# A change to a kernel

A Trainium2 kernel in raw Bass. Each change is traced through the code before it is run; then its result is given, and at the end why.

## The inputs

From the reference program:

~~~python
kernel_name = 'mk_gps_d1_gnn_r8_17e58e'
~~~

The reference program's inputs, by name, type and shape:

~~~text
x: float32 [1250, 512]
src: int32 [21250]
dst: int32 [21250]
edge_weight: float32 [21250]
L0_gnn_Wm: float32 [512, 256]
L0_gnn_bm: float32 [256]
L0_gnn_W1: float32 [512, 128]
L0_gnn_b1: float32 [128]
L0_gnn_gamma: float32 [128]
L0_gnn_beta: float32 [128]
L0_gnn_W2: float32 [128, 512]
L0_gnn_b2: float32 [512]
L0_mix_Wq: float32 [512, 512]
L0_mix_bq: float32 [512]
L0_mix_Wk: float32 [512, 512]
L0_mix_bk: float32 [512]
L0_mix_Wv: float32 [512, 512]
L0_mix_bv: float32 [512]
L0_mix_Wp: float32 [512, 512]
L0_mix_bp: float32 [512]
L0_ffn_Ws: float32 [512, 8]
L0_ffn_bs: float32 [8]
L0_ffn_W1: float32 [8, 512, 256]
L0_ffn_b1: float32 [8, 256]
L0_ffn_W2: float32 [8, 256, 512]
L0_ffn_b2: float32 [8, 512]
~~~

## The kernel

This version passes the check below. Parts that the changes do not touch are left out, as marked.

~~~python
from contextlib import ExitStack
import numpy as np
import concourse.bass as bass
import concourse.mybir as mybir
F32 = mybir.dt.float32
I32 = mybir.dt.int32
F16 = mybir.dt.float16
F32R = mybir.dt.float32r
ALU = mybir.AluOpType
ACT = mybir.ActivationFunctionType
X = mybir.AxisListType.X
N, D, NE = 1250, 512, 21250
TP, NT = 125, 10
KD = D // 128
H, DH = 8, 64
MD, GH = D // 2, D // 4
E, F = 8, 256
KF = F // 128
EC = NE // TP
CH = 128
NC = (N + E * (CH - 1)) // CH
RING = 8
PADID = 2000
W_ROW = D + 4
R_P, R_RS, R_NM = D, D + 1, D + 2
LN_EPS = 1e-5
WIN = 250
NW = N // WIN
AW = WIN + 1
# ... lines 30 to 45 stand in the diff
HALVES, HW = {}, 0
for _n, _w in (("ones", TP), ("before", TP), ("strip", 2 * (NG + 1)), ("upto", NG)):
    HALVES[_n] = (HW, _w)
    HW += _w
BIAS, BW = {}, 0
for _n, _w in (("q", D), ("k", D), ("p", D), ("g2", D), ("s", E), ("m", MD)):
    BIAS[_n] = (BW, _w)
    BW += _w
BIAS1, BIAS2 = BIAS["p"][0], BIAS["m"][0]
SMALL, SW = {}, 0
for _n, _w in (("gamma", 1), ("beta", 1), ("g1", 1), ("b1", KF * E), ("ws", KD * E), ("w2g", D)):
    SMALL[_n] = (SW, _w)
    SW += _w
FOLD, FW = {}, 0
for _n, _w in (("wmt", 2 * D), ("w1g", KD * GH), ("bm", 2)):
    FOLD[_n] = (FW, _w)
    FW += _w
REGION = 41184
WN = 3 * D
WP = WN + MD
LOTS = [(2 * i, min(2 * i + 2, NG)) for i in range((NG + 1) // 2)]
def build(nc, x, edge_src, edge_dst, edge_w, consts, halves, biases, small, fold, wqkv, wp, bvt, w1f, w2f, b2f, out):
    with ExitStack() as ctx:
        def sb(name, shape, dt=F32):
            return ctx.enter_context(nc.sbuf_tensor(name, shape, dt))
        def sem(name):
            return ctx.enter_context(nc.semaphore(name))
        slots = nc.dram_tensor("slots", [SLOTS, RW], F32).ap()
        x1_rows = nc.dram_tensor("x1_rows", [N, W_ROW], F32).ap()
# ... lines 75 to 78 left out
        rec_all = sb("rec", [128, NT * D])
        rec = rec_all[0:TP, :].rearrange("p (t n) -> p t n", t=NT)
        bv_col = sb("bv_col", [128, KD])
        xn = sb("xn", [TP, 2, D])
        def const(name):
            a, w = CONSTS[name]
            return cst[:, a:a + w]
        def half(name):
            a, w = HALVES[name]
            return hlf[:, a:a + w]
        def bias(name):
            a, w = BIAS[name]
            return bia[0:TP, a:a + w]
        def little(name):
# ... lines 93 to 98 stand in the diff
        w_raw = place("w_raw", 0, [128, KD, WN])
        w_hi = place("w_hi", 6144, [128, KD, WP], F32R)
        w_lo = place("w_lo", 13312, [128, KD, WP], F32R)
        q_sb = place("q_sb", 20480, [TP, NT, D])
        k_sb = place("k_sb", 25600, [TP, 2, D])
# ... lines 104 to 108 left out
        wp_raw = place("wp_raw", 32216, [128, KD, D])
        wp_hi = place("wp_hi", 34264, [128, KD, D], F32R)
        wp_lo = place("wp_lo", 36312, [128, KD, D], F32R)
        qT = place("qT", 0, [128, KD, N])
        ao = k_sb
        E0 = 34264
        hot = place("hot", E0, [TP, EC, NB], F16)
        record = place("record", E0 + 4256, [TP, EC, RW])
        src_i = place("src_i", E0 + 4936, [TP, EC], I32)
        dst_i = place("dst_i", E0 + 5112, [TP, EC], I32)
        wraw = place("wraw", E0 + 5288, [TP, EC])
        s_hi = place("s_hi", E0 + 5464, [TP, EC], I32)
        d_hi = place("d_hi", E0 + 5640, [TP, EC], I32)
        bucket = place("bucket", E0 + 5816, [TP, EC])
# ... lines 123 to 141 stand in the diff
        w2_lo = place("w2_lo", 8192, [128, KF, E * D], F32R)
        b2_sb = place("b2_sb", 16384, [128, E * D])
        row_hot = place("row_hot", 25136, [TP, NT, CH], F16)
        chunk_tag = place("chunk_tag", 25776, [TP, NT, NC], F16)
        rec_c = rec_all[:, 0:RING * W_ROW].rearrange("p (r n) -> p r n", r=RING)
        h_sb = place("h_sb", 25864, [128, 2, F])
        hT = place("hT", 26376, [128, 2, KF, CH])
        hT_hi = place("hT_hi", 26888, [128, 2, KF, CH], F32R)
        hT_lo = place("hT_lo", 27400, [128, 2, KF, CH], F32R)
# ... lines 151 to 155 left out
        xs = place("xs", 29656, [128, 2, D])
        xsT = place("xsT", 30680, [128, 2, KD, CH])
        y_sb = place("y_sb", 31704, [128, 2, D])
        o_sb = place("o_sb", 32728, [128, 2, D])
# ... lines 160 to 165 left out
        hmax = sb("hmax", [TP, 2, H])
        hsum = sb("hsum", [TP, 2, H])
        hrec = sb("hrec", [TP, 2, H])
        ctxd = sb("ctxd", [128, 4, 130])
        rden = sb("rden", [TP, 2, 2, 2])
# ... lines 171 to 179 stand in the diff
        valid = sb("valid", [TP, NT])
        oh16 = sb("oh16", [TP, NT, E], F16)
        best = sb("best", [TP, NT])
        lmax = sb("lmax", [TP, NT])
        psm = sb("psm", [TP, NT])
        cnt_i = sb("cnt_i", [TP, 2, E], I32)
        cnt = sb("cnt", [TP, 4, E])
        pos_i = sb("pos_i", [TP, NT], I32)
        ownf = sb("ownf", [1, NC])
        own_i = sb("own_i", [1, NC], I32)
        posf = sb("posf", [TP, 2, NT])
        rc_i = sb("rc_i", [TP, 2, NT], I32)
# ... lines 192 to 206 stand in the diff
            return bank[3 + w][:, 0:WIN]
        def upd_at(t):
            return bank[2 + t % 2][0:TP, :]
        def x2_at(t):
            return bank[4 + t % 2]
        def piece(a, i):
            half = E * D // 2
            return a[:, i // 2, i % 2 * half:(i % 2 + 1) * half]
        w1g = fld[:, FOLD["w1g"][0]:FOLD["w1g"][0] + KD * GH].rearrange("p (a k n) -> p a k n", a=2, k=2)
        wmt = fld[:, 0:2 * D].rearrange("p (k n) -> p k n", k=2)
        bm_col = fld[:, FOLD["bm"][0]:FOLD["bm"][0] + 2]
        ld_const, ld_half, ld_edge, ld_w, ld_bias, ld_small, ld_fold = (
            sem("ld_const"), sem("ld_half"), sem("ld_edge"), sem("ld_w"), sem("ld_bias"), sem("ld_small"),
            sem("ld_fold"))
        ld_x = [sem("ld_x0"), sem("ld_x1")]
        ld_wp, ld_w1, ld_b2, ld_bias2 = sem("ld_wp"), sem("ld_w1"), sem("ld_b2"), sem("ld_bias2")
        ld_wk = [sem(f"ld_wk{k}") for k in range(KD)]
        ld_w2k = [sem(f"ld_w2k{i}") for i in range(4)]
        ld_rec = [sem(f"ld_rec{r}") for r in range(RING)]
        ld_got = sem("ld_got")
        slot_zero, slot_st, x1_st = sem("slot_zero"), sem("slot_st"), sem("x1_st")
        out_st = [sem("out_st0"), sem("out_st1")]
        zeros_set, top_col, top_row, top_val, top_bc, top_sb, w_exp = (
            sem("zeros_set"), sem("top_col"), sem("top_row"), sem("top_val"), sem("top_bc"), sem("top_sb"), sem("w_exp"))
        hot_ok, count_ps, count_ok, total_ps, first_ok, own_ok, own_ps, at_ok = (
            sem("hot_ok"), sem("count_ps"), sem("count_ok"), sem("total_ps"), sem("first_ok"), sem("own_ok"),
            sem("own_ps"), sem("at_ok"))
        pre_ps, pick_ok, lot_ok = sem("pre_ps"), sem("pick_ok"), sem("lot_ok")
        fold_ps, fold_hi, fold_ok, foldb_ok = sem("fold_ps"), sem("fold_hi"), sem("fold_ok"), sem("foldb_ok")
        w_hi_ok, w_lo_ok, xT_lo_ok, wp_hi_ok, wp_lo_ok, aoT_lo_ok = (
            sem("w_hi_ok"), sem("w_lo_ok"), sem("xT_lo_ok"), sem("wp_hi_ok"), sem("wp_lo_ok"), sem("aoT_lo_ok"))
        stat_ok, var_ok, std_ok, xn_ok, xT_ps, xT_ok = (
            sem("stat_ok"), sem("var_ok"), sem("std_ok"), sem("xn_ok"), sem("xT_ps"), sem("xT_ok"))
        q_ps, k_ps, v_ps, m_ps = sem("q_ps"), sem("k_ps"), sem("v_ps"), sem("m_ps")
        q_got, k_got, v_ok, m_ok = sem("q_got"), sem("k_got"), sem("v_ok"), sem("m_ok")
        shifted, exp_ok, soft_ok, qT_ps, qT_ok, ctx_ps, ctx_ok, ctx_ok1, ctxd_zero = (
            sem("shifted"), sem("exp_ok"), sem("soft_ok"), sem("qT_ps"), sem("qT_ok"), sem("ctx_ps"), sem("ctx_ok"),
            sem("ctx_ok1"), sem("ctxd_zero"))
# ... lines 245 to 252 stand in the diff
            sem("hid_ps"), sem("hidc_ok"), sem("hn_ps"), sem("hvar_ok"), sem("hstd_ok"), sem("hn_ok"), sem("hT_ps"),
            sem("hidT_ok"), sem("upd_ps"), sem("upd_ok"), sem("relu_ok"), sem("x1_ok"))
        var2_ok, std2_ok, x2_ok, x2T_ps, x2T_ok, log_ps, log_ok, lexp_ok, oh_ok, rank_ps = (
            sem("var2_ok"), sem("std2_ok"), sem("x2_ok"), sem("x2T_ps"), sem("x2T_ok"), sem("log_ps"),
            sem("log_ok"), sem("lexp_ok"), sem("oh_ok"), sem("rank_ps"))
        fac_ok, fac_st, tab_ok, ctab_ps, id_ok, exp_of = (
            sem("fac_ok"), sem("fac_st"), sem("tab_ok"), sem("ctab_ps"), sem("id_ok"), sem("exp_of"))
        w2_hi_ok, w2_lo_ok, w2_lo_ok0, hT_hi_ok, hT_lo_ok = (
            sem("w2_hi_ok"), sem("w2_lo_ok"), sem("w2_lo_ok0"), sem("hT_hi_ok"), sem("hT_lo_ok"))
        xs_ok, xsT_ps, xsT_ok, h_ps, h_ok, hc_ps, gelu_ok, y_ps, y_ok, o_ok = (
            sem("xs_ok"), sem("xsT_ps"), sem("xsT_ok"), sem("h_ps"), sem("h_ok"), sem("hc_ps"), sem("gelu_ok"),
            sem("y_ps"), sem("y_ok"), sem("o_ok"))
        v_step = sem("v_step")
# ... lines 266 to 276 left out
        block = ctx.enter_context(nc.Block())
        @block.sync
        def _(sp):
            def edges(v):
                return v.rearrange("(p c) -> p c", p=TP)
            split(sp, lambda a, b: src_i[a:b], lambda a, b: edges(edge_src)[a:b], ld_edge)
            split(sp, lambda a, b: dst_i[a:b], lambda a, b: edges(edge_dst)[a:b], ld_edge)
            split(sp, lambda a, b: wraw[a:b], lambda a, b: edges(edge_w)[a:b], ld_w)
# ... lines 285 to 292 stand in the diff
                split(sp, lambda a, b: rec[a:b, t0:t0 + 5, :], lambda a, b: xv[a:b, t0:t0 + 5, :], ld_x[h])
            sp.dma_start(fld[:, :], fold).then_inc(ld_fold, 16)
            for k in range(KD):
                sp.dma_start(w_raw[:, k, :], wqkv[:, k, :]).then_inc(ld_wk[k], 16)
            sp.dma_start(bia[:, 0:BIAS1], biases[0:BIAS1].partition_broadcast(128)).then_inc(ld_bias, 16)
            sp.dma_start(wp_raw[:, :, :], wp).then_inc(ld_wp, 16)
            sp.dma_start(bv_col[:, :], bvt).then_inc(ld_wp, 16)
            sp.dma_start(bia[:, BIAS1:BIAS2], biases[BIAS1:BIAS2].partition_broadcast(128)).then_inc(ld_bias2, 16)
            sp.dma_start(sml[:, :], small).then_inc(ld_small, 16)
            sp.wait_ge(mix_ps, NT)
            sp.wait_ge(slot_st, 16 * EC)
            sp.dma_start(got[:, :, :], slots.rearrange("(p c) k -> p c k", p=128)).then_inc(ld_got, 16)
            sp.dma_start(w1_sb[0][:, :, :], w1f[:, 0:KD // 2, :]).then_inc(ld_w1, 16)
            sp.wait_ge(hid_ps, NW)
            for i in range(4):
                sp.dma_start(piece(w2_raw, i), piece(w2f, i)).then_inc(ld_w2k[i], 16)
            sp.dma_start(w1_sb[1][:, :, :], w1f[:, KD // 2:KD, :]).then_inc(ld_w1, 16)
            sp.dma_start(b2_sb[:, :], b2f.partition_broadcast(128)).then_inc(ld_b2, 16)
            for t in range(NT):
                sp.wait_ge(x1_ok, t + 1)
                split(sp, lambda a, b: x1_rows[t * TP + a:t * TP + b, 0:D], lambda a, b: rec[a:b, t, :], x1_st)
            sp.wait_ge(fac_ok, 1)
            sp.dma_start(x1_rows.rearrange("(t p) n -> p t n", p=TP)[:, :, D:W_ROW],
                         factors[:, :, :]).then_inc(fac_st, 16)
        @block.gpsimd
        def _(pool):
            pool.memset(zeros[:, :], 0.0).then_inc(zeros_set, 1)
            pool.wait_ge(slot_zero, 16)
            pool.wait_ge(w_exp, 1)
            for g in range(NG):
                if g == 0 or lot_of[g] != lot_of[g - 1]:
                    pool.wait_ge(lot_ok, lot_of[g] + 1)
# ... lines 325 to 343 stand in the diff
                pool.tensor_tensor(rec[:, t, :], rec[:, t, :], upd[:, t % 2, :], ALU.add).then_inc(x1_ok, 1)
            pool.wait_ge(w2_hi_ok, 1)
            pool.tensor_tensor(piece(w2_lo, 0), piece(w2_raw, 0), piece(w2_hi, 0), ALU.subtract).then_inc(w2_lo_ok0, 1)
            pool.wait_ge(x1_st, 32 * NT)
            pool.wait_ge(fac_st, 16)
            pool.wait_ge(id_ok, 1)
            def gather(c):
                if c >= RING:
                    pool.wait_ge(o_ok, c - RING + 1)
                pool.indirect_dma_start(rec_c[:, c % RING, :], None, x1_rows,
                                        bass.IndirectOffsetOnAxis(ap=get_i[:, c:c + 1], axis=0)
# ... lines 355 to 357 left out
            for c in range(NC):
                pool.wait_ge(o_ok, c + 1)
                pool.indirect_dma_start(out, bass.IndirectOffsetOnAxis(ap=out_i[:, c:c + 1], axis=0),
                                        o_sb[:, c % 2, :], None, bounds_check=N - 1,
# ... lines 362 to 367 left out
        def _(pe):
# ... lines 369 to 371 left out
            pe.transpose(bank[3][0:1, 0:TP], top[:, 0:1], ident[0:TP, 0:TP]).then_inc(top_row, 1)
# ... lines 373 to 380 left out
            pe.matmul(bank[4][0:TP, 0:1], ones[0:1, 0:TP], top[0:1, 2:3], start=True, stop=True).then_inc(top_bc, 1)
# ... lines 382 to 384 left out
            def prefix(g):
# ... lines 386 to 389 left out
                pe.matmul(p3, half("before")[0:TP, :], hg, start=True, stop=False, skip_group_check=True)
                for s in range(1, GC):
                    pe.matmul(p3[:, s:GC, :], half("ones")[0:TP, :], hg[:, 0:GC - s, :], start=False, stop=False,
                              skip_group_check=True)
                if g == 0:
                    pe.wait_ge(first_ok, 1)
                pe.matmul(p3, half("upto")[0:NG + 1, g:g + 1].to_broadcast([NG + 1, TP]),
                          counts[:, :].unsqueeze(1).to_broadcast([NG + 1, GC, NB]), start=False, stop=True,
                          skip_group_check=True).then_inc(pre_ps, 1)
# ... lines 399 to 401 left out
            for m in range(KD):
                for k in range(2):
                    mm = pe.matmul(bank[(5, 7)[m // 2]][:, m % 2 * MD:(m % 2 + 1) * MD].rearrange("p (a n) -> p a n", a=2),
                                   wmt[:, k, m * 128:(m + 1) * 128], w1g[:, :, k, :],
                                   start=(k == 0 and m % 2 == 0), stop=(k == 1), skip_group_check=True)
            mm.then_inc(fold_ps, 1)
            pe.wait_ge(top_sb, 1)
            for k in range(2):
                mm = pe.matmul(bank[4][0:TP, 0:MD].rearrange("p (a n) -> p a n", a=2),
                               bm_col[:, k:k + 1].to_broadcast([128, TP]), w1g[:, :, k, :],
# ... lines 412 to 420 stand in the diff
                    pe.wait_ge(xT_lo_ok, t)
                    if t >= 3:
                        pe.wait_ge(qT_ok, t - 2)
                for k in range(KD):
                    mm = pe.transpose(bank[0][:, k * TP:(k + 1) * TP], xn[:, t % 2, k * 128:(k + 1) * 128],
                                      ident[0:TP, 0:TP])
# ... lines 427 to 433 left out
            def project(t):
                pe.wait_ge(xT_ok, t + 1)
                pe.wait_ge(xT_lo_ok, t + 1)
                if t == 0:
                    pe.wait_ge(w_hi_ok, KD)
                    pe.wait_ge(w_lo_ok, KD)
                    pe.wait_ge(at_ok, 1)
# ... lines 441 to 455 left out
            def context(t):
# ... lines 457 to 466 left out
                for k in range(KD):
                    kk = k_sb[:, r, k * 128:(k + 1) * 128]
                    first, last = t == 0 and k == 0, t == NT - 1
                    mm = pe.matmul(ctx_at(k), kk, v_sb[:, r, k, :], start=first or (t == 0 and k == 3), stop=last,
                                   skip_group_check=True)
# ... lines 472 to 497 left out
            def ao_turn(t):
                pe.wait_ge(ao_ok, t + 1)
                if t == 1:
                    pe.wait_ge(row_ok, 1)
# ... lines 502 to 507 left out
            def mix_out(t):
                pe.wait_ge(aoT_ok, t + 1)
                if t >= 2:
                    pe.wait_ge(mix_ok, t - 1)
# ... lines 512 to 524 left out
            for t in range(NT):
                if t + 2 < NT:
                    attend(t + 2)
                if t + 1 < NT:
                    ao_turn(t + 1)
# ... lines 530 to 544 stand in the diff
                if n >= 3:
                    m = n - 3
                    pe.wait_ge(turn_a if m % 2 == 0 else turn_v, m // 2 + 1)
                for j in range(lo, hi):
                    mm = pe.transpose(turn_at(n)[0:TP, (j - lo) * TP:(j - lo + 1) * TP],
                                      adjw[:, t, j // 2, j % 2 * TP:(j % 2 + 1) * TP], ident[0:TP, 0:TP])
                mm.then_inc(turn_ps, 1)
            def inward(t):
                for w in range(NW):
# ... lines 554 to 560 stand in the diff
                    adj_turn(t, part_)
                inward(t)
            ws = little("ws").rearrange("p (k e) -> p k e", k=KD)
            def outward(w, half_):
                for j in range(5 * half_, 5 * half_ + 5):
                    mm = pe.matmul(hid_at(w), msg[:, j, 0:GH], adjT[:, j, w * WIN:(w + 1) * WIN], start=False,
                                   stop=(j == NT - 1), skip_group_check=True)
                if half_ == 1:
                    mm.then_inc(hid_ps, 1)
            def hid_turn(w):
# ... lines 571 to 573 left out
                for i in range(2):
                    mm = pe.transpose(bank[0][0:TP, i * GH:(i + 1) * GH], hidc[:, w % 2, i * TP:(i + 1) * TP], ident)
                mm.then_inc(hn_ps, 1)
            def hid_back(w):
# ... lines 578 to 580 left out
                for i in range(2):
                    mm = pe.transpose(bank[1][:, i * TP:(i + 1) * TP], hid[:, w % 2, i, :], ident[0:TP, 0:TP])
# ... lines 583 to 597 left out
            def route(t):
                pe.wait_ge(x2T_ok, t + 1)
                pe.wait_ge(hidT_ok, min(t // 2 + 3, NW))
# ... lines 601 to 686 left out
        def _(dve):
            steps = [0]
            def own_step(ins):
                ins.then_inc(v_step, 1)
                steps[0] += 1
                dve.wait_ge(v_step, steps[0])
# ... lines 693 to 697 left out
            dve.scalar_tensor_tensor(bucket[:, :], s_hi[:, :], float(NW), d_hi[:, :], ALU.mult, ALU.add)
            dve.scalar_tensor_tensor(record[:, :, 0], s_hi[:, :], -float(TP), src_i[:, :], ALU.mult, ALU.add)
            dve.scalar_tensor_tensor(record[:, :, 1], d_hi[:, :], -float(WIN), dst_i[:, :], ALU.mult, ALU.add)
            dve.wait_ge(ld_w, 32)
            own_step(dve.tensor_reduce(top[:, 0:1], wraw[:, :], X, ALU.max))
# ... lines 703 to 705 left out
            for i in range(4):
                a, b = 4 * GC * i, (4 * GC * (i + 1) if i < 3 else EC)
                dve.tensor_tensor(hot[:, a:b, :], const("buck")[0:TP, :].unsqueeze(1).to_broadcast([TP, b - a, NB]),
                                  bucket[:, a:b].unsqueeze(2).to_broadcast([TP, b - a, NB]),
                                  ALU.is_equal).then_inc(hot_ok, 1)
                if i == 0:
                    dve.wait_ge(top_row, 1)
                    own_step(dve.tensor_reduce(top[0:1, 1:2], bank[3][0:1, 0:TP], X, ALU.max))
                    dve.tensor_scalar(top[0:1, 2:3], top[0:1, 1:2], 0.0, -1.0, ALU.max, ALU.mult).then_inc(top_val, 1)
            dve.wait_ge(count_ps, 1)
            with nc.allow_low_precision(reason="whole numbers up to GC * TP, exact in float16"):
                dve.tensor_reduce(counts[:, :], bank[2][0:NG + 1, 0:GC * NB].rearrange("p (c b) -> p b c", c=GC), X,
                                  ALU.add).then_inc(count_ok, 1)
            dve.memset(prs[:, 2, :], 0.0)
# ... lines 720 to 732 stand in the diff
                                           hot[:, g * GC:(g + 1) * GC, :], ALU.mult))
                with nc.allow_low_precision(reason="whole numbers below SLOTS, one of them not zero"):
                    dve.tensor_reduce(slot_i[:, g * GC:(g + 1) * GC], picked[:, :, :], X, ALU.add).then_inc(pick_ok, 1)
                dve.wait_ge(pick_ok, g + 1)
            def finish_lot(i):
                g0, g1 = LOTS[i]
                a, b = g0 * GC, g1 * GC
                own_step(dve.tensor_scalar(s_hi[:, a:b], slot_i[:, a:b], CH.bit_length() - 1, None,
                                           ALU.logical_shift_right))
# ... lines 742 to 753 stand in the diff
                    dve.wait_ge(ld_x[t // 5], 32)
                dve.bn_stats(stat[:, t, :], rec[:, t, 0:D]).then_inc(stat_ok, 1)
            def norm_var(t):
                dve.wait_ge(stat_ok, t + 1)
                dve.bn_aggr(mv[:, t, :], stat[:, t, :]).then_inc(var_ok, 1)
            for t in range(NT + 1):
                if t < NT:
                    norm_stats(t)
                if t >= 1:
                    norm_var(t - 1)
# ... lines 764 to 771 stand in the diff
            for i in range(2):
                dve.wait_ge(fold_hi, i + 1)
                dve.tensor_tensor(w_lo[:, 2 * i:2 * i + 2, WN:WP], bank[(5, 7)[i]][:, :].rearrange("p (k n) -> p k n", k=2),
                                  w_hi[:, 2 * i:2 * i + 2, WN:WP], ALU.subtract).then_inc(fold_ok, 1)
            dve.wait_ge(std_ok, 1)
            own_step(dve.reciprocal(rstd[:, :], std[:, :]))
            def norm(t):
                if t >= 2:
                    dve.wait_ge(xT_ps, t - 1)
                dve.tensor_scalar(xn[:, t % 2, :], rec[:, t, 0:D], mv[:, t, 0:1], rstd[:, t:t + 1],
                                  ALU.subtract, ALU.mult).then_inc(xn_ok, 1)
            def xT_split(t):
                dve.wait_ge(xT_ok, t + 1)
                dve.tensor_tensor(xT_lo[:, t % 2, :, :], bank[0][:, 0:KD * TP].rearrange("p (k n) -> p k n", k=KD),
                                  xT_hi[:, t % 2, :, :], ALU.subtract).then_inc(xT_lo_ok, 1)
# ... lines 787 to 793 left out
            for t in range(NT):
# ... lines 795 to 798 left out
                def shift(i, b, a, ps, got_):
                    dve.wait_ge(ps, t + 1)
                    dve.tensor_tensor(a, bank[3 + i][0:TP, :], bias(b), ALU.add).then_inc(got_, 1)
                    dve.wait_ge(got_, t + 1)
                    own_step(dve.tensor_reduce(hmax[:, i, :], heads[i], X, ALU.max))
                    dve.tensor_tensor(heads[i], heads[i], hmax[:, i, :].unsqueeze(2).to_broadcast([TP, H, DH]),
                                      ALU.subtract).then_inc(shifted, 1)
# ... lines 806 to 819 left out
                dve.tensor_tensor(msg[:, t, :], bank[6][0:TP, 0:MD], bias("m"), ALU.add).then_inc(m_ok, 1)
# ... lines 821 to 827 left out
            for k in range(KD):
                dve.tensor_tensor(wp_lo[:, k, :], wp_raw[:, k, :], wp_hi[:, k, :], ALU.subtract).then_inc(wp_lo_ok, 1)
            dve.wait_ge(ctx_ps, NT)
            ctx_copies(dve.tensor_copy, 0).then_inc(ctx_ok, 1)
            def aoT_split(t):
                dve.wait_ge(aoT_ok, t + 1)
                dve.tensor_tensor(xT_lo[:, t % 2, :, :], bank[5 + t % 2][:, 0:KD * TP].rearrange("p (k n) -> p k n", k=KD),
                                  xT_hi[:, t % 2, :, :], ALU.subtract).then_inc(aoT_lo_ok, 1)
            def attend(t):
# ... lines 837 to 849 left out
                dve.tensor_tensor(ao[:, t % 2, :], ao[:, t % 2, :], q_sb[:, t, :], ALU.add).then_inc(ao_ok, 1)
            def mix_add(t):
                dve.wait_ge(mix_ps, t + 1)
                dve.tensor_tensor(rec[:, t, :], rec[:, t, :], bank[t % 2][0:TP, :], ALU.add).then_inc(mix_ok, 1)
            for t in range(NT):
                attend(t)
                if t == 0:
                    dve.wait_ge(row_ps, 1)
                    dve.wait_ge(ld_bias2, 16)
                    dve.tensor_tensor(bias("p"), bias("p"), bank[6][0:TP, :], ALU.add).then_inc(row_ok, 1)
# ... lines 860 to 866 left out
            dve.memset(adj[:, :], 0.0).then_inc(adj_zero, 1)
            mix_add(NT - 2)
            mix_add(NT - 1)
            dve.memset(d_hot[:, :, WIN:AW], 1.0)
            for t in range(NT):
                dve.wait_ge(mix_ok, t + 1)
                dve.tensor_tensor(rec[:, t, :], rec[:, t, :], bias("p"), ALU.add).then_inc(bp_ok, 1)
# ... lines 874 to 884 stand in the diff
            own_step(dve.reciprocal(rinv[:, :], rse[:, :]))
            dve.engine_nop().then_inc(rinv_ok, 1)
            def turn_copy(n):
                t, part_ = n // 3, n % 3
                lo, hi = (0, 4, 8)[part_], (4, 8, 10)[part_]
                dve.wait_ge(turn_ps, n + 1)
                dve.tensor_copy(adjT[:, lo:hi, t * TP:(t + 1) * TP],
                                turn_at(n)[0:TP, 0:(hi - lo) * TP].rearrange("p (j n) -> p j n", j=hi - lo)
                                ).then_inc(turn_v, 1)
            def scale_adj(t):
                a = adjw[:, t, :, 0:WIN]
                dve.tensor_scalar(a, a, rinv[:, t:t + 1], None, ALU.mult).then_inc(odd_ok, 1)
# ... lines 897 to 903 left out
            def hid_var(w):
                dve.wait_ge(hn_ps, w + 1)
                for i in range(2):
                    last = dve.bn_stats(stat[:, 2 * w + i, :], bank[0][0:TP, i * GH:(i + 1) * GH])
# ... lines 908 to 921 left out
            def upd_bias(t):
# ... lines 923 to 925 left out
                dve.tensor_tensor(upd[:, t % 2, :], upd_at(t), bias("g2"), ALU.add).then_inc(upd_ok, 1)
            def x1_norm(t):
# ... lines 928 to 933 left out
                dve.tensor_scalar(xn[:, t % 2, :], rec[:, t, :], mv[:, t, 0:1], None, ALU.subtract).then_inc(x2_ok, 1)
# ... lines 935 to 965 left out
            dve.tensor_tensor(oh16[:, :, :], prefer, over_e(best[:, :]), ALU.is_equal).then_inc(oh_ok, 1)
# ... lines 967 to 986 left out
            dve.tensor_tensor(row_hot[:, :, :], const("cols")[0:TP, 0:CH].unsqueeze(1).to_broadcast([TP, NT, CH]),
                              posf[:, 0, :].unsqueeze(2).to_broadcast([TP, NT, CH]), ALU.is_equal)
            own_step(dve.tensor_tensor(chunk_hot[:, :, :], const("cols")[0:TP, 0:NC].unsqueeze(1).to_broadcast([TP, NT, NC]),
                                       posf[:, 1, :].unsqueeze(2).to_broadcast([TP, NT, NC]), ALU.is_equal))
            dve.tensor_tensor(chunk_tag[:, :, :], chunk_hot[:, :, :],
                              const("tag")[0:TP, :].unsqueeze(2).to_broadcast([TP, NT, NC]), ALU.mult).then_inc(tab_ok, 1)
# ... lines 993 to 995 left out
            dve.tensor_scalar(own_i[:, :], ownf[:, :], float(E - 1), None, ALU.min).then_inc(exp_of, 1)
# ... lines 997 to 999 left out
            dve.tensor_scalar(get_i[:, :], idf[:, :], float(N - 1), None, ALU.min).then_inc(id_ok, 1)
# ... lines 1001 to 1005 left out
            def finish(c):
                e = dve.value_load(own_i[0:1, c:c + 1], min_val=0, max_val=E - 1)
                dve.wait_ge(y_ps, c + 1)
                dve.tensor_tensor(y_sb[:, c % 2, :], bank[3 + c % 2][:, :], b2_sb[:, bass.ds(e * D, D)],
                                  ALU.add).then_inc(y_ok, 1)
# ... lines 1011 to 1013 left out
                dve.scalar_tensor_tensor(o_sb[:, c % 2, :], y_sb[:, c % 2, :],
                                         rec_c[:, c % RING, R_P:R_P + 1], rec_c[:, c % RING, 0:D], ALU.mult, ALU.add).then_inc(o_ok, 1)
            def hT_split(c):
                dve.wait_ge(hT_hi_ok, c + 1)
                dve.tensor_tensor(hT_lo[:, c % 2, :, :], hT[:, c % 2, :, :], hT_hi[:, c % 2, :, :],
                                  ALU.subtract).then_inc(hT_lo_ok, 1)
            for i in range(1, 4):
                dve.wait_ge(w2_hi_ok, i + 1)
                dve.tensor_tensor(piece(w2_lo, i), piece(w2_raw, i), piece(w2_hi, i),
                                  ALU.subtract).then_inc(w2_lo_ok, 1)
# ... lines 1024 to 1033 left out
        def _(act):
# ... lines 1035 to 1037 left out
            for k in range(KD):
                act.wait_ge(ld_wk[k], 16)
                act.activation(w_hi[:, k, 0:WN], w_raw[:, k, :], ACT.Copy).then_inc(w_hi_ok, 1)
            act.wait_ge(fold_ps, 1)
            for i in range(2):
                act.activation(w_hi[:, 2 * i:2 * i + 2, WN:WP], bank[(5, 7)[i]][:, :].rearrange("p (k n) -> p k n", k=2),
                               ACT.Copy).then_inc(fold_hi, 1)
            act.wait_ge(var_ok, NT)
            act.activation(std[:, :], mv[:, :, 1], ACT.Sqrt, bias=const("eps")[0:TP, :]).then_inc(std_ok, 1)
            def x_copy(t):
# ... lines 1048 to 1050 left out
                act.activation(xT_hi[:, t % 2, :, :],
                               bank[0][:, 0:KD * TP].rearrange("p (k n) -> p k n", k=KD), ACT.Copy).then_inc(xT_ok, 1)
            def q_copy(t):
# ... lines 1054 to 1056 left out
                act.activation(qT[:, :, t * TP:(t + 1) * TP],
                               bank[0][:, 0:KD * TP].rearrange("p (k n) -> p k n", k=KD), ACT.Copy).then_inc(qT_ok, 1)
            x_copy(0)
            for t in range(NT):
# ... lines 1061 to 1068 left out
                if t == NT - 2:
                    act.wait_ge(ld_wp, 32)
                    act.wait_ge(pick_ok, NG)
                    act.activation(wp_hi[:, :, :], wp_raw[:, :, :], ACT.Copy).then_inc(wp_hi_ok, 1)
# ... lines 1073 to 1075 left out
                act.activation(v_sb[:, t % 2, :, 0:128], bank[5][0:TP, :].rearrange("p (k n) -> p k n", k=KD),
                               ACT.Copy).then_inc(v_ok, 1)
# ... lines 1078 to 1082 left out
            ctx_copies(lambda dst, src: act.activation(dst, src, ACT.Copy), 1).then_inc(ctx_ok1, 1)
            act.wait_ge(m_ps, NT)
            for t in range(NT):
                act.wait_ge(aoT_ps, t + 1)
                if t >= 2:
                    act.wait_ge(mix_ps, t - 1)
# ... lines 1089 to 1100 stand in the diff
            def turn_copy(n):
                t, part_ = n // 3, n % 3
                lo, hi = (0, 4, 8)[part_], (4, 8, 10)[part_]
                act.wait_ge(turn_ps, n + 1)
                act.activation(adjT[:, lo:hi, t * TP:(t + 1) * TP],
                               turn_at(n)[0:TP, 0:(hi - lo) * TP].rearrange("p (j n) -> p j n", j=hi - lo),
                               ACT.Copy).then_inc(turn_a, 1)
# ... lines 1108 to 1116 left out
            def hid_copy(w):
# ... lines 1118 to 1120 left out
                act.activation(hidc[:, w % 2, :], hid_at(w), ACT.Identity, bias=little("g1")).then_inc(hidc_ok, 1)
            def hid_std(w):
                act.wait_ge(hvar_ok, w + 1)
                act.activation(std[:, 2 * w:2 * w + 2], mv[:, 2 * w:2 * w + 2, 1], ACT.Sqrt,
                               bias=const("eps")[0:TP, :]).then_inc(hstd_ok, 1)
# ... lines 1126 to 1131 left out
            def relu(t):
                act.wait_ge(upd_ok, t + 1)
                act.activation(upd[:, t % 2, :], upd[:, t % 2, :], ACT.Relu, scale=valid[:, t:t + 1]).then_inc(relu_ok, 1)
            def x2_copy(t):
# ... lines 1136 to 1138 left out
                act.activation(x2T[:, t % 2, :, :],
                               x2_at(t)[:, 0:KD * TP].rearrange("p (k n) -> p k n", k=KD), ACT.Copy).then_inc(x2T_ok, 1)
            def w2_high(i):
                act.wait_ge(ld_w2k[i], 16)
                act.activation(piece(w2_hi, i), piece(w2_raw, i), ACT.Copy).then_inc(w2_hi_ok, 1)
# ... lines 1144 to 1156 left out
            act.activation(std[:, :], mv[:, :, 1], ACT.Sqrt, bias=const("eps")[0:TP, :]).then_inc(std2_ok, 1)
# ... lines 1158 to 1166 left out
            def xs_copy(c):
# ... lines 1168 to 1170 left out
                act.activation(xsT[:, c % 2, :, :], bank[7 * (c % 2)][:, :].rearrange("p (k n) -> p k n", k=KD),
                               ACT.Copy).then_inc(xsT_ok, 1)
            def gelu(c):
# ... lines 1174 to 1177 left out
                for f in range(KF):
                    b1 = little("b1").rearrange("p (f e) -> p f e", f=KF)
                    act.activation(hT[:, c % 2, f, :], bank[2][:, f * CH:(f + 1) * CH], ACT.Gelu,
                                   bias=b1[:, f, bass.ds(e, 1)]).then_inc(gelu_ok, 1)
                act.wait_ge(gelu_ok, 2 * c + 2)
                act.activation(hT_hi[:, c % 2, :, :], hT[:, c % 2, :, :], ACT.Copy).then_inc(hT_hi_ok, 1)
            for i in range(1, 4):
                w2_high(i)
            act.activation(std[:, 0:1], const("eps")[0:TP, :], ACT.Gelu)
# ... lines 1187 to 1198 left out
def constants():
    c = np.zeros((128, CW), np.float32)
    p = np.arange(128)
    def put(name, v):
        a, w = CONSTS[name]
        c[:, a:a + w] = v
    put("ident", np.eye(128))
# ... lines 1206 to 1212 stand in the diff
    put("eps", LN_EPS)
    return c
def half_constants():
    c = np.zeros((128, HW), np.float16)
    p = np.arange(128)
    def put(name, v):
        a, w = HALVES[name]
        c[:, a:a + w] = v
    put("ones", 1.0)
    put("before", p[:, None] < np.arange(TP)[None, :])
    put("strip", np.arange(2 * (NG + 1))[None, :] == NG)
    put("upto", p[:, None] <= np.arange(NG)[None, :])
    return c
def kernel(x, src, dst, edge_weight, L0_gnn_Wm, L0_gnn_bm, L0_gnn_W1, L0_gnn_b1, L0_gnn_gamma, L0_gnn_beta,
# ... lines 1227 to 1230 left out
    def arr(a):
        return np.asarray(a)
# ... lines 1233 to 1258 left out
~~~

## The check

Each version is built for the chip and then run in the instruction-level simulator with its race detector on. The run must end, and the outputs must be finite and agree with the reference within bounds. A version can fail by a data race, a semaphore race, a deadlock, NaN or inf, wrong values, a read of memory that it has not written, or a refusal by the build. The simulator fills memory that was never written with NaN and refuses most reads of bytes that still belong to an earlier tile.

## Change 1, to the kernel above

~~~diff
--- before.py
+++ after.py
@@ -30,16 +30,17 @@
 NB = NT * NW
 GC = 10
 NG = EC // GC
-PAIR = 2 * CH
-NP = (NE + NB * (PAIR - 1)) // PAIR
-NCH = 2 * NP
+NCH = (NE + NB * (CH - 1)) // CH
 SLOTS = NCH * CH
 RW = 4
 DIV = 1049
-BATCH = 32
-RB, RE = 6, 4
+BATCH = 16
+RB = 6
+WB0, WBANKS, IDLE_IN, IDLE_OUT = 2, 4, 6, 7
+TRASH, SPARE = NB * AW, 4
+HALF = 112
 CONSTS, CW = {}, 0
-for _n, _w in (("ident", 128), ("ones", 128), ("cols", WIN), ("buck", NB), ("pairs", 2),
+for _n, _w in (("ident", 128), ("ones", 128), ("cols", WIN), ("buck", NB), ("chunks", 2), ("trash", 1),
                ("tag", NT), ("prefer", NT * E), ("chunk", NC * E), ("eps", 1)):
     CONSTS[_n] = (CW, _w)
     CW += _w
@@ -93,6 +94,7 @@
             a, w = SMALL[name]
             return sml[:, a:a + w]
         ident, ones = const("ident"), const("ones")
+        ones_row, zero_col = half("ones")[0:1, :], half("before")[0:1, 0:1]
         base = (nc.sbuf_usable_end - 4 * REGION) // 32 * 32
         def place(name, col, shape, dt=F32):
             return nc.alloc_sbuf_tensor_at(name, shape, dt, offset=base + 4 * col)
@@ -123,19 +125,18 @@
         slot_i = place("slot_i", E0 + 5992, [TP, EC], I32)
         row_i = place("row_i", E0 + 6168, [TP, EC], I32)
         picked = place("picked", E0 + 6344, [TP, GC, NB])
-        zeros = place("zeros", E0 + 6848, [128, 44])
-        adj = place("adj", 0, [TP, NB * AW])
-        adjw = adj[:, :].rearrange("p (t w n) -> p t w n", t=NT, w=NW)
-        adjT = place("adjT", 12552, [TP, NT, N])
+        zeros = place("zeros", E0 + 6344, [128, 172])
+        adj = place("adj", 0, [TP, (NB + SPARE) * AW])
+        adjw = adj[:, 0:NB * AW].rearrange("p (t w n) -> p t w n", t=NT, w=NW)
+        adjT = place("adjT", 13560, [TP, NT, N])
         got = place("got", 32216, [128, NCH, RW])
         s_hot = place("s_hot", 33272, [128, RB, 126])
         d_hot = place("d_hot", 34032, [128, RB, 252])
-        part = place("part", 35552, [TP, RE, 252])
-        hidc = place("hidc", 25056, [128, 2, WIN])
-        hid = place("hid", 25560, [TP, 2, 2, GH])
-        hidT = place("hidT", 26072, [128, 2, WIN])
-        upd = place("upd", 26576, [TP, 2, D])
-        x2T = place("x2T", 27600, [128, 2, KD, TP])
+        hidc = place("hidc", 26064, [128, 2, WIN])
+        hid = place("hid", 26568, [TP, 2, 2, GH])
+        hidT = place("hidT", 27080, [128, 2, WIN])
+        upd = place("upd", 27584, [TP, 2, D])
+        x2T = place("x2T", 28608, [128, 2, KD, TP])
         w1_sb = [place("w1a", 36568, [128, KD // 2, E * F]), place("w1b", 20480, [128, KD // 2, E * F])]
         w2_hi = place("w2_hi", 0, [128, KF, E * D], F32R)
         w2_raw = place("w2_raw", 8192, [128, KF, E * D])
@@ -171,9 +172,11 @@
         counts = sb("counts", [NG + 1, NB], F16)
         pr_i = sb("pr_i", [TP, 2, NB], I32)
         prs = sb("prs", [TP, 3, NB])
-        own_w = sb("own_w", [TP, 2, NB])
-        own_c = sb("own_c", [TP, 2])
-        at_i = sb("at_i", [1, 2 * TP], I32)
+        some = sb("some", [TP, NB])
+        of_b = sb("of_b", [TP, 4, 2, NB])
+        of_c = sb("of_c", [TP, 5, 2])
+        bank_i = sb("bank_i", [TP, 2, 2], I32)
+        at_i = sb("at_i", [8, 128], I32)
         rs = sb("rs", [TP, NT])
         rse = sb("rse", [TP, NT])
         rinv = sb("rinv", [TP, NT])
@@ -192,15 +195,14 @@
         idf = sb("idf", [128, NC])
         out_i = sb("out_i", [128, NC], I32)
         get_i = sb("get_i", [128, NC], I32)
-        bank = [ctx.enter_context(nc.psum_tensor(f"bank{i}", [128, 512], F32)) for i in range(8)]
+        banks = ctx.enter_context(nc.psum_tensor("banks", [128, 8, 512], F32))
+        bank = [banks[:, i, :] for i in range(8)]
         def pre_at(g):
             return bank[6 if g == 1 else 1][0:TP, 0:GC * NB]
         def ctx_at(k):
             return bank[7][:, k * 129:(k + 1) * 129] if k < 3 else bank[2][:, 0:129]
         def num_at(t, half):
             return bank[((3, 2), (4, 7))[t % 2][half]][0:TP, 0:260].rearrange("p (k n) -> p k n", k=2)
-        def pair_at(i):
-            return bank[2 + i % 4][0:TP, 0:AW]
         def turn_at(n):
             return bank[n % 3]
         def hid_at(w):
@@ -245,8 +247,7 @@
         row_ps, row_ok, bp_ok = sem("row_ps"), sem("row_ok"), sem("bp_ok")
         num_ps, num_used, ao_ok, aoT_ps, aoT_ok, mix_ps, mix_ok = (
             sem("num_ps"), sem("num_used"), sem("ao_ok"), sem("aoT_ps"), sem("aoT_ok"), sem("mix_ps"), sem("mix_ok"))
-        adj_zero, pair_hot, pair_ps, part_ok, add_ok = (
-            sem("adj_zero"), sem("pair_hot"), sem("pair_ps"), sem("part_ok"), sem("add_ok"))
+        adj_zero, chunk_ok, chunk_ps, win_ok = sem("adj_zero"), sem("chunk_ok"), sem("chunk_ps"), sem("win_ok")
         rinv_ok, even_ok, odd_ok, turn_ps, turn_a, turn_v = (
             sem("rinv_ok"), sem("even_ok"), sem("odd_ok"), sem("turn_ps"), sem("turn_a"), sem("turn_v"))
         hid_ps, hidc_ok, hn_ps, hvar_ok, hstd_ok, hn_ok, hT_ps, hidT_ok, upd_ps, upd_ok, relu_ok, x1_ok = (
@@ -285,8 +286,8 @@
             sp.dma_start(cst[:, :], consts).then_inc(ld_const, 16)
             sp.dma_start(hlf[:, :], halves).then_inc(ld_half, 16)
             sp.wait_ge(zeros_set, 1)
-            slots_v = slots.rearrange("(p a n) k -> p a (n k)", p=128, a=24)
-            sp.dma_start(slots_v, zeros[:, :].unsqueeze(1).to_broadcast([128, 24, 44])).then_inc(slot_zero, 16)
+            slots_v = slots.rearrange("(p a n) k -> p a (n k)", p=128, a=5)
+            sp.dma_start(slots_v, zeros[:, :].unsqueeze(1).to_broadcast([128, 5, 172])).then_inc(slot_zero, 16)
             xv = x.rearrange("(t p) d -> p t d", p=TP)
             for h in range(2):
                 t0 = 5 * h
@@ -325,19 +326,6 @@
                 for c in range(g * GC, (g + 1) * GC):
                     pool.indirect_dma_start(slots, bass.IndirectOffsetOnAxis(ap=row_i[:, c:c + 1], axis=0),
                                             record[:, c, :], None).then_inc(slot_st, 16)
-            pool.wait_ge(at_ok, 1)
-            pool.wait_ge(adj_zero, 1)
-            at = [pool.alloc_register(f"at{i}") for i in range(BATCH)]
-            for i in range(NP):
-                if i % BATCH == 0:
-                    n = min(BATCH, NP - i)
-                    pool.load(at[0:n], at_i[0:1, i:i + n])
-                a = pool.snap(at[i % BATCH], min_val=0, max_val=(NB - 1) * AW)
-                pool.wait_ge(part_ok, i + 1)
-                if i >= 1:
-                    pool.wait_ge(add_ok, i)
-                pool.tensor_tensor(adj[:, bass.ds(a, AW)], adj[:, bass.ds(a, AW)], part[:, i % RE, 0:AW],
-                                   ALU.add).then_inc(add_ok, 1)
             pool.wait_ge(bp_ok, NT)
             for t in range(NT):
                 pool.wait_ge(relu_ok, t + 1)
@@ -412,9 +400,8 @@
                                start=(k == 0), stop=(k == 1))
             mm.then_inc(fold_ps, 1)
             pe.wait_ge(own_ok, 1)
-            for i in range(2):
-                mm = pe.transpose(bank[3][0:1, i * TP:(i + 1) * TP], own_c[:, i:i + 1], ident[0:TP, 0:TP])
-            mm.then_inc(own_ps, 1)
+            pe.transpose(bank[3][0:8, 0:TP], of_c[:, 0:4, :].rearrange("p a i -> p (a i)"), ident[0:TP, 0:TP]
+                         ).then_inc(own_ps, 1)
             def x_turn(t):
                 pe.wait_ge(xn_ok, t + 1)
                 if t >= 1:
@@ -530,15 +517,24 @@
                 mix_out(t)
             pe.wait_ge(num_used, NT)
             pe.wait_ge(aoT_lo_ok, NT)
-            for i in range(NP):
-                if i >= 4:
-                    pe.wait_ge(part_ok, i - 3)
-                for j in range(2):
-                    c = 2 * i + j
-                    pe.wait_ge(pair_hot, c + 1)
-                    mm = pe.matmul(pair_at(i), s_hot[:, c % RB, 0:TP], d_hot[:, c % RB, 0:AW],
-                                   start=(j == 0), stop=(j == 1))
-                mm.then_inc(pair_ps, 1)
+            pe.wait_ge(row_ok, 1)
+            at = [pe.alloc_register(f"pe_at{i}") for i in range(2 * BATCH)]
+            for c in range(NCH):
+                i = c % BATCH
+                if i == 0:
+                    h, o = c // HALF, c % HALF
+                    n = min(BATCH, NCH - c)
+                    pe.load(at[0:n], at_i[h:h + 1, o:o + n])
+                    pe.load(at[BATCH:BATCH + n], at_i[2 + h:3 + h, o:o + n])
+                b_in = pe.snap(at[i], min_val=WB0, max_val=WB0 + WBANKS - 1)
+                b_new = pe.snap(at[BATCH + i], min_val=WB0, max_val=IDLE_IN)
+                if c >= WBANKS:
+                    pe.wait_ge(win_ok, c - WBANKS + 1)
+                pe.matmul(banks[0:TP, bass.ds(b_new, 1), AW + 1:AW + 2], ones_row, zero_col, start=True, stop=False,
+                          skip_group_check=True)
+                pe.wait_ge(chunk_ok, c + 1)
+                pe.matmul(banks[0:TP, bass.ds(b_in, 1), 0:AW], s_hot[:, c % RB, 0:TP], d_hot[:, c % RB, 0:AW],
+                          start=False, stop=True, skip_group_check=True).then_inc(chunk_ps, 1)
             def adj_turn(t, part_):
                 n = 3 * t + part_
                 lo, hi = (0, 4, 8)[part_], (4, 8, 10)[part_]
@@ -554,7 +550,7 @@
                     pe.matmul(hid_at(w), msg[:, t, GH:MD], adjw[:, t, w, 0:WIN], start=(t == 0),
                               stop=False, skip_group_check=True)
             pe.wait_ge(mix_ok, NT)
-            pe.wait_ge(part_ok, NP)
+            pe.wait_ge(win_ok, NCH)
             for t in range(NT):
                 pe.wait_ge(even_ok if t % 2 == 0 else odd_ok, t // 2 + 1)
                 for part_ in range(3):
@@ -720,13 +716,13 @@
             dve.wait_ge(top_bc, 1)
             dve.tensor_copy(top[:, 3:4], bank[4][0:TP, 0:1]).then_inc(top_sb, 1)
             dve.wait_ge(total_ps, 1)
-            own_step(dve.tensor_scalar(pr_i[:, 0, :], bank[3][0:TP, 256:256 + NB], float(PAIR - 1), None, ALU.add))
-            own_step(dve.tensor_scalar(pr_i[:, 1, :], pr_i[:, 0, :], PAIR.bit_length() - 1, None,
+            own_step(dve.tensor_scalar(pr_i[:, 0, :], bank[3][0:TP, 256:256 + NB], float(CH - 1), None, ALU.add))
+            own_step(dve.tensor_scalar(pr_i[:, 1, :], pr_i[:, 0, :], CH.bit_length() - 1, None,
                                        ALU.logical_shift_right))
             own_step(dve.tensor_copy(prs[:, 0, :], pr_i[:, 1, :]))
             own_step(dve.tensor_tensor_scan(prs[:, 1, :], prs[:, 0, :], prs[:, 2, :], 0.0, ALU.add, ALU.add))
             own_step(dve.tensor_tensor(prs[0:1, 2, :], prs[0:1, 1, :], prs[0:1, 0, :], ALU.subtract))
-            dve.tensor_scalar(counts[0:1, :], prs[0:1, 2, :], float(PAIR), None, ALU.mult).then_inc(first_ok, 1)
+            dve.tensor_scalar(counts[0:1, :], prs[0:1, 2, :], float(CH), None, ALU.mult).then_inc(first_ok, 1)
             def pick(g):
                 dve.wait_ge(pre_ps, g + 1)
                 own_step(dve.tensor_tensor(picked[:, :, :], pre_at(g).rearrange("p (c b) -> p c b", c=GC),
@@ -742,12 +738,32 @@
                 own_step(dve.tensor_scalar(bucket[:, a:b], s_hi[:, a:b], -float(SLOTS - 1), None, ALU.mult))
                 dve.scalar_tensor_tensor(row_i[:, a:b], slot_i[:, a:b], float(NCH), bucket[:, a:b], ALU.mult,
                                          ALU.add).then_inc(lot_ok, 1)
+            dve.wait_ge(slot_zero, 16)
             pick(0)
             pick(1)
             finish_lot(0)
-            own_step(dve.tensor_tensor(own_w[:, :, :], prs[:, 1:2, :].to_broadcast([TP, 2, NB]),
-                                       const("pairs")[0:TP, :].unsqueeze(2).to_broadcast([TP, 2, NB]), ALU.is_le))
-            own_step(dve.tensor_reduce(own_c[:, :], own_w[:, :, :], X, ALU.add))
+            ends = prs[:, 1:2, :].to_broadcast([TP, 2, NB])
+            chunks = const("chunks")[0:TP, :].unsqueeze(2).to_broadcast([TP, 2, NB])
+            dve.tensor_scalar(some[:, :], prs[:, 0, :], 0.0, None, ALU.is_gt)
+            dve.tensor_tensor(of_b[:, 0, :, :], ends, chunks, ALU.is_le)
+            dve.tensor_tensor(of_b[:, 2, :, :], ends, chunks, ALU.is_equal)
+            own_step(dve.scalar_tensor_tensor(of_b[:, 3, :, :], ends, -1.0, chunks, ALU.add, ALU.is_equal))
+            own_step(dve.tensor_tensor(of_b[:, 1, :, :], of_b[:, 0, :, :],
+                                       some[:, :].unsqueeze(1).to_broadcast([TP, 2, NB]), ALU.mult))
+            own_step(dve.tensor_reduce(of_c[:, 0:4, :], of_b[:, :, :, :], X, ALU.add))
+            dve.tensor_copy(bank_i[:, 0, :], of_c[:, 1, :])
+            dve.tensor_scalar(of_c[:, 4, :], of_c[:, 0, :], float(NB - 1), float(AW), ALU.min, ALU.mult)
+            own_step(dve.tensor_scalar(of_c[:, 2:4, :], of_c[:, 2:4, :], 1.0, None, ALU.min))
+            dve.tensor_copy(of_c[0:1, 2, 0:1], ones[0:1, 0:1])
+            own_step(dve.tensor_scalar(bank_i[:, 1, :], bank_i[:, 0, :], WBANKS - 1, None, ALU.bitwise_and))
+            own_step(dve.tensor_scalar(of_c[:, 0, :], bank_i[:, 1, :], float(WB0), None, ALU.add))
+            dve.scalar_tensor_tensor(of_b[:, 0, 0, 0:2], of_c[:, 0, :], -float(IDLE_IN), of_c[:, 2, :], ALU.add, ALU.mult)
+            dve.scalar_tensor_tensor(of_b[:, 0, 0, 2:4], of_c[:, 0, :], -float(IDLE_OUT), of_c[:, 3, :], ALU.add, ALU.mult)
+            own_step(dve.scalar_tensor_tensor(of_b[:, 0, 0, 4:6], of_c[:, 4, :], const("trash")[0:TP, :], of_c[:, 3, :],
+                                              ALU.subtract, ALU.mult))
+            dve.tensor_scalar(of_c[:, 1, :], of_b[:, 0, 0, 0:2], float(IDLE_IN), None, ALU.add)
+            dve.tensor_scalar(of_c[:, 2, :], of_b[:, 0, 0, 2:4], float(IDLE_OUT), None, ALU.add)
+            own_step(dve.tensor_scalar(of_c[:, 3, :], of_b[:, 0, 0, 4:6], const("trash")[0:TP, :], None, ALU.add))
             dve.engine_nop().then_inc(own_ok, 1)
             def norm_stats(t):
                 if t % 5 == 0:
@@ -764,8 +780,7 @@
             dve.wait_ge(fold_ps, 2)
             dve.tensor_copy(bias("m"), bank[4][0:TP, 0:MD]).then_inc(foldb_ok, 1)
             dve.wait_ge(own_ps, 1)
-            dve.tensor_scalar(at_i[:, :], bank[3][0:1, 0:2 * TP], float(NB - 1), float(AW), ALU.min, ALU.mult
-                              ).then_inc(at_ok, 1)
+            dve.tensor_copy(at_i[:, 0:TP], bank[3][0:8, 0:TP]).then_inc(at_ok, 1)
             for k in range(KD):
                 dve.wait_ge(w_hi_ok, k + 1)
                 dve.tensor_tensor(w_lo[:, k, 0:WN], w_raw[:, k, :], w_hi[:, k, 0:WN], ALU.subtract).then_inc(w_lo_ok, 1)
@@ -874,11 +889,11 @@
             dve.wait_ge(ld_got, 16)
             for c in range(NCH):
                 if c >= RB:
-                    dve.wait_ge(pair_ps, (c - RB) // 2 + 1)
+                    dve.wait_ge(chunk_ps, c - RB + 1)
                 dve.tensor_scalar(d_hot[:, c % RB, 0:WIN], const("cols"), got[:, c, 1:2], None, ALU.is_equal)
                 dve.tensor_scalar(s_hot[:, c % RB, 0:TP], const("cols")[:, 0:TP], got[:, c, 0:1], got[:, c, 2:3],
-                                  ALU.is_equal, ALU.mult).then_inc(pair_hot, 1)
-            dve.wait_ge(add_ok, NP)
+                                  ALU.is_equal, ALU.mult).then_inc(chunk_ok, 1)
+            dve.wait_ge(win_ok, NCH)
             own_step(dve.tensor_reduce(rs[:, :], adjw[:, :, :, WIN], X, ALU.add))
             dve.tensor_scalar(valid[:, :], rs[:, :], 0.0, None, ALU.is_gt)
             own_step(dve.tensor_scalar(rse[:, :], rs[:, :], 1e-6, None, ALU.add))
@@ -1089,12 +1104,24 @@
                 act.activation(xT_hi[:, t % 2, :, :],
                                bank[5 + t % 2][:, 0:KD * TP].rearrange("p (k n) -> p k n", k=KD),
                                ACT.Copy).then_inc(aoT_ok, 1)
-            act.wait_ge(ld_got, 16)
-            for i in range(NP):
-                act.wait_ge(pair_ps, i + 1)
-                if i >= RE:
-                    act.wait_ge(add_ok, i - RE + 1)
-                act.activation(part[:, i % RE, 0:AW], pair_at(i), ACT.Copy).then_inc(part_ok, 1)
+            act.wait_ge(at_ok, 1)
+            act.wait_ge(adj_zero, 1)
+            act.wait_ge(mix_ok, NT)
+            at = [act.alloc_register(f"act_at{i}") for i in range(2 * BATCH)]
+            for c in range(NCH):
+                i = c % BATCH
+                if i == 0:
+                    h, o = c // HALF, c % HALF
+                    n = min(BATCH, NCH - c)
+                    act.load(at[0:n], at_i[4 + h:5 + h, o:o + n])
+                    act.load(at[BATCH:BATCH + n], at_i[6 + h:7 + h, o:o + n])
+                b_out = act.snap(at[i], min_val=WB0, max_val=IDLE_OUT)
+                w = act.snap(at[BATCH + i], min_val=0, max_val=TRASH + (SPARE - 1) * AW)
+                act.wait_ge(chunk_ps, c + 1)
+                if c >= SPARE:
+                    act.wait_ge(win_ok, c - SPARE + 1)
+                act.activation(adj[:, bass.ds(w, AW)].unsqueeze(1), banks[0:TP, bass.ds(b_out, 1), 0:AW], ACT.Copy
+                               ).then_inc(win_ok, 1)
             def scale_adj(t):
                 a = adjw[:, t, :, 0:WIN]
                 act.activation(a, a, ACT.Copy, scale=rinv[:, t:t + 1]).then_inc(even_ok, 1)
@@ -1206,7 +1233,8 @@
     put("ones", 1.0)
     put("cols", np.arange(WIN)[None, :])
     put("buck", np.arange(NB)[None, :])
-    put("pairs", p[:, None] + TP * np.arange(2)[None, :])
+    put("chunks", p[:, None] + HALF * np.arange(2)[None, :])
+    put("trash", TRASH + p[:, None] % SPARE * AW)
     put("tag", PADID - (np.arange(NT)[None, :] * TP + p[:, None]))
     put("prefer", np.tile(E - np.arange(E), NT)[None, :])
     put("chunk", np.repeat(np.arange(NC), E)[None, :])
~~~

### Trace

**Step 1, the diff in order.**
- Constants: chunks of 128 replace pairs; BATCH 16; WB0/WBANKS/IDLE_IN/IDLE_OUT, TRASH, SPARE, HALF; const "chunks" and "trash" replace "pairs".
- `ones_row`, `zero_col` views of `hlf`.
- Layout: `zeros` onto `picked`; `adj` gets 4 spare windows; `adjT`, `hidc`, `hid`, `hidT`, `upd`, `x2T` move up 1008 columns; `part` goes.
- `some`, `of_b`, `of_c`, `bank_i`, `at_i` replace `own_w`, `own_c` and the old `at_i`.
- One PSUM tensor `banks`; `bank[i]` are views.
- Semaphores `chunk_ok`, `chunk_ps`, `win_ok` replace four.
- SP: zero DMA reshaped. Pool: add loop removed.
- PE: one transpose for the tables; chunk loop with dynamic banks.
- DVE: chunk tables, `slot_zero` wait, `at_i` copy, `chunk_ps`/`win_ok` waits.
- ACT: dynamic copy of bank into window.

**Step 2, sizes.** EC=170, NB=50, AW=251. NCH=(21250+50·127)//128=27600//128=215; SLOTS=27520. Per partition 215 rows = 5·43, and 43·4=172, matching `[128, 5, 172]`. `row_i` intermediates reach 27520·215≈5.9M, below 2^24. `counts` row 0 holds multiples of 128 up to 27520, exact in float16 (spacing 16).

**Step 3, `zeros` on `picked`.** Can `picked` overwrite the DMA source? `dve.wait_ge(slot_zero, 16)` precedes `pick(0)`. The DMA needs only `zeros_set`, Pool's first instruction, so no cycle arises.

**Step 4, placement.** `adj` is 54·251=13554 columns, below 13560. `adjT` ends at 26060, `hidc` 26564, `hid` 27080, `hidT` 27580, `upd` 28608, `x2T` 29608. `got` ends at 33076, before `s_hot` at 33272. The longer `adj` now reaches `w_lo` (13312 on), whose readers are the projections. DVE has waited `ctx_ps` NT before its memset, and matmuls complete in order. `adjT` now covers part of `ao` (25600 on), but its writes follow the chunk phase, which PE enters after all `ao` turns. `row_hot`, `chunk_tag` and `h_sb` now lie on `adjT`; they are written after routing, which follows `hid_ps`. The buffers of lines 151 to 155 are not printed, so their overlap with the moved `x2T` cannot be judged.

The new small tensors add 200+1600+40+16+512 bytes and one constant column, against 1408 removed: about 964 bytes more per partition. The whole total depends on unprinted allocations.

**Step 5, the tables.** Entry p,i stands for chunk c=p+112i. `of_b[0]` counts buckets with end ≤ c, giving the bucket index, empty ones included. `of_b[1]` counts only nonempty ones, giving the bank sequence. `of_b[2]` marks a start and `of_b[3]` a last chunk; empties can repeat an end, so `min 1.0` is needed and present. Chunk 0 is forced by the copy of `ones[0:1, 0:1]`.

Example: ends 0,3,3,5. Chunk 3 has index 3 (three ends ≤ 3), nonempty count 1, start flag 2→1. Chunk 2 has last flag 2→1 and index 1, the correct bucket. For c at the total, a start occurs with no last, and the slots hold zeros; its output goes to trash.

Are the DVE dependencies held? `of_b[1]` reads `some` and `of_b[0]` after the `own_step` of `of_b[3]`; VectorE is strict FIFO, so that later increment covers the earlier ones. `bank_i[:, 0]` is read after the `min` step. The 0:2, 2:4 and 4:6 columns are written after the step on `of_c[:, 0]` and read after the step on 4:6. Every pair has a step between.

Results: `of_c` 0 = 2+(n&3); 1 = that or 6; 2 = that or 7; 3 = window or trash. Largest is 12550+753=13303, within `max_val`.

**Step 6, transpose and loads.** `(a i)` gives row 2a+i, so rows h, 2+h, 4+h, 6+h are the four tables. 112/16=7, so no batch straddles halves. Last batch: c=208, h=1, o=96, n=7, columns 96 to 102, all among the 125 written. `at_ok` is awaited by PE in `project(0)` and by ACT directly. Some loads start at partitions 1 to 7 rather than 0; the Trainium skill does not say whether a register load minds this.

**Step 7, accumulation.** Does the flag scheme add up? The clearing matmul writes column 252 over 125 partitions with `start=True`. The Trainium skill's PSUM page has such a matmul clear bits over the bank across touched quadrants, here all four. The chunk matmul with `start=False` then overwrites on the first trip and adds on later ones. `zero_col` is 0<0, hence 0. Non-start chunks clear bank 6, which nobody reads. An operand-shape question remains: the output is [125,1,251] and `d_hot` is [128,251]. Free counts agree; no printed line shows a refusal on rank.

**Step 8, entering the banks.** The chunk loop writes banks 2 to 6. Last readers: context numerators in 2, 3, 4, 7, closed by `num_used` NT; attention transposes in 5 and 6, ACT's read preceding DVE's through `aoT_ok` and closed by `aoT_lo_ok` NT; bank 6's row by the new `row_ok` wait. DVE's `mix_add` is on 0 and 1. ACT's idle read of bank 7, columns 0:251, finds what odd-t numerators wrote (0:260), finite and quiet, since `chunk_ps` follows `num_used`.

**Step 9, bank reuse.** Could PE clear a bank that ACT is still reading? A bank returns after four nonempty buckets, so its previous last chunk is at most c-4. PE waits `win_ok >= c-3`, meaning chunks 0 to c-4 are copied: at c=4 the wait is 1, at c=214 it is 211. Between these, PE writes a different bank from the one ACT reads, and idle reads are on 7, which PE leaves alone. No same-bank pair overlaps.

**Step 10, progress and trash.** ACT's chunk c needs `chunk_ps` c+1; PE's needs `chunk_ok` c+1 and older `win_ok`; DVE's needs `chunk_ps` c-5. All point backwards. Trash slots repeat at c-4, covered by `win_ok >= c-3`. 112 is a multiple of 4, so trash cycles cleanly across halves. Empty windows keep the memset zeros, ordered by `adj_zero`.

**Step 11, removed waits.** Pool lost `at_ok` and `adj_zero`, used only by the removed add. ACT lost `ld_got`, which guarded `part`; it now writes only `adj`. DVE's row sums and PE's `inward` wait `win_ok` 215, closing `adj` and banks 3 to 7. The next `scale_adj` waits stand in omitted lines.

**Step 12, weighing.** No printed line yields a fault. The riskiest access is the dynamic clear and reuse of banks 2 to 5 beside ACT's read, closed by `pe.wait_ge(win_ok, c - WBANKS + 1)`. Residual doubt lies with builder acceptance of dynamic operands, registers and space. The forecast is a pass.

Verdict before the run: it passes the check (chance of passing: 74 in 100).

### Result

The version passed the check. It also gave the right result on a Trainium2 chip.

## Why change 1 passed

A near version failed with a data race:

~~~text
RaceCondition: Single-core race (core 0)
WRITE(adj_75) without proper synchronization with prior op WRITE(adj_75) which is Activation instruction #214, but this WRITE is only synchronized with Activation instructions through #213.
Prior Instruction I-10764 : ACT Activation out=[dt.float32@adj_75_set:R[Activation_tmp_10762][[12801, 125], [1, 251]]] in=[dt.float32@banks_set:R[Activation_tmp_10758][[4096, 125], [1, 251]], 0, 1, 0] func=ActivationFunctionType.Copy  update:S[win_ok]++1
[cut]
~~~

From that version to this one:

~~~diff
--- before.py
+++ after.py
@@ -38,8 +38,8 @@
 RB = 6
 WB0, WBANKS, IDLE_IN, IDLE_OUT = 2, 4, 6, 7
-TRASH = NB * AW
+TRASH, SPARE = NB * AW, 4
 HALF = 112
 CONSTS, CW = {}, 0
-for _n, _w in (("ident", 128), ("ones", 128), ("cols", WIN), ("buck", NB), ("chunks", 2),
+for _n, _w in (("ident", 128), ("ones", 128), ("cols", WIN), ("buck", NB), ("chunks", 2), ("trash", 1),
                ("tag", NT), ("prefer", NT * E), ("chunk", NC * E), ("eps", 1)):
     CONSTS[_n] = (CW, _w)
@@ -127,15 +127,15 @@
         picked = place("picked", E0 + 6344, [TP, GC, NB])
         zeros = place("zeros", E0 + 6344, [128, 172])
-        adj = place("adj", 0, [TP, (NB + 1) * AW])
+        adj = place("adj", 0, [TP, (NB + SPARE) * AW])
         adjw = adj[:, 0:NB * AW].rearrange("p (t w n) -> p t w n", t=NT, w=NW)
-        adjT = place("adjT", 12808, [TP, NT, N])
+        adjT = place("adjT", 13560, [TP, NT, N])
         got = place("got", 32216, [128, NCH, RW])
         s_hot = place("s_hot", 33272, [128, RB, 126])
         d_hot = place("d_hot", 34032, [128, RB, 252])
-        hidc = place("hidc", 25312, [128, 2, WIN])
-        hid = place("hid", 25816, [TP, 2, 2, GH])
-        hidT = place("hidT", 26328, [128, 2, WIN])
-        upd = place("upd", 26832, [TP, 2, D])
-        x2T = place("x2T", 27856, [128, 2, KD, TP])
+        hidc = place("hidc", 26064, [128, 2, WIN])
+        hid = place("hid", 26568, [TP, 2, 2, GH])
+        hidT = place("hidT", 27080, [128, 2, WIN])
+        upd = place("upd", 27584, [TP, 2, D])
+        x2T = place("x2T", 28608, [128, 2, KD, TP])
         w1_sb = [place("w1a", 36568, [128, KD // 2, E * F]), place("w1b", 20480, [128, KD // 2, E * F])]
         w2_hi = place("w2_hi", 0, [128, KF, E * D], F32R)
@@ -760,9 +760,9 @@
             dve.scalar_tensor_tensor(of_b[:, 0, 0, 0:2], of_c[:, 0, :], -float(IDLE_IN), of_c[:, 2, :], ALU.add, ALU.mult)
             dve.scalar_tensor_tensor(of_b[:, 0, 0, 2:4], of_c[:, 0, :], -float(IDLE_OUT), of_c[:, 3, :], ALU.add, ALU.mult)
-            own_step(dve.scalar_tensor_tensor(of_b[:, 0, 0, 4:6], of_c[:, 4, :], -float(TRASH), of_c[:, 3, :], ALU.add,
-                                              ALU.mult))
+            own_step(dve.scalar_tensor_tensor(of_b[:, 0, 0, 4:6], of_c[:, 4, :], const("trash")[0:TP, :], of_c[:, 3, :],
+                                              ALU.subtract, ALU.mult))
             dve.tensor_scalar(of_c[:, 1, :], of_b[:, 0, 0, 0:2], float(IDLE_IN), None, ALU.add)
             dve.tensor_scalar(of_c[:, 2, :], of_b[:, 0, 0, 2:4], float(IDLE_OUT), None, ALU.add)
-            own_step(dve.tensor_scalar(of_c[:, 3, :], of_b[:, 0, 0, 4:6], float(TRASH), None, ALU.add))
+            own_step(dve.tensor_scalar(of_c[:, 3, :], of_b[:, 0, 0, 4:6], const("trash")[0:TP, :], None, ALU.add))
             dve.engine_nop().then_inc(own_ok, 1)
             def norm_stats(t):
@@ -1117,6 +1117,8 @@
                     act.load(at[BATCH:BATCH + n], at_i[6 + h:7 + h, o:o + n])
                 b_out = act.snap(at[i], min_val=WB0, max_val=IDLE_OUT)
-                w = act.snap(at[BATCH + i], min_val=0, max_val=TRASH)
+                w = act.snap(at[BATCH + i], min_val=0, max_val=TRASH + (SPARE - 1) * AW)
                 act.wait_ge(chunk_ps, c + 1)
+                if c >= SPARE:
+                    act.wait_ge(win_ok, c - SPARE + 1)
                 act.activation(adj[:, bass.ds(w, AW)].unsqueeze(1), banks[0:TP, bass.ds(b_out, 1), 0:AW], ACT.Copy
                                ).then_inc(win_ok, 1)
@@ -1233,4 +1235,5 @@
     put("buck", np.arange(NB)[None, :])
     put("chunks", p[:, None] + HALF * np.arange(2)[None, :])
+    put("trash", TRASH + p[:, None] % SPARE * AW)
     put("tag", PADID - (np.arange(NT)[None, :] * TP + p[:, None]))
     put("prefer", np.tile(E - np.arange(E), NT)[None, :])
~~~

The easiest place to break is ACT's dynamic write to `adj`. Every chunk that does not end a bucket still copies bank 7 into a spare window. In the near version that window was the single `TRASH = NB * AW`, with no wait in ACT's loop on its own copies; only PE's wait on `win_ok`, which covers copies four or more chunks back, stood behind `chunk_ps`. The message reports a WRITE of `adj_75` against a prior WRITE, Activation instruction #214 (I-10764), synchronized only through #213. Its row of 12801 is 51·251, the near version's 50 windows and one spare. The part shown does not name the later write; the repair changes only the spare windows, the placements that follow from them and ACT's wait, so it is a later copy to that same spare window.

This version rotates the spare by `TRASH + p[:, None] % SPARE * AW` and adds `act.wait_ge(win_ok, c - SPARE + 1)`. Chunk c reuses the slot of chunk c-4, whose copy brings `win_ok` to c-3, exactly the value awaited. Since 112 is a multiple of 4, the rotation holds across the halves. ACT's chunk loop writes each real window at most once, and its zeros are ordered by `adj_zero`.

The deciding rule, that queue order on ACT does not order two overlapping writes for the checker, is read from the message together with the diff. PSUM reuse is held by `pe.wait_ge(win_ok, c - WBANKS + 1)`. Whether the near version harms a chip: not run.

The trace in hindsight. Step 10 decides it: trash slots "repeat at c-4, covered by" `win_ok` at c-3, the exact place the near version lacked. Step 9 closes the PSUM side: waits of 1 at c=4 and 211 at c=214 recount correctly, as do NCH 215, the `adj` width 13554 and the largest start 13303. The last step names bank reuse as riskiest, while the near run broke on the trash window. The pass settles, for the build and simulator, the doubts on register loads from partitions 1 to 7, on operand rank, on space and on the `x2T` neighbours; the chip's right result supports the same. Steps 4 and 11 leaned partly on left-out lines (the order of the late buffers, the `scale_adj` waits).

To carry over. When a loop with register-held offsets sends unwanted results to a dump window, check that two writes by the same engine, other than PE's matmuls, to that window are separated by a completion wait or an explicit drain, and that the number of dump slots is at least the distance back to the newest write the wait covers.
